# A change to a kernel

A Trainium2 kernel in raw Bass. Each change is traced through the code before it is run; then its result is given, and at the end why.

## The inputs

The reference program's inputs, by name, type and shape:

~~~text
L0_attn_hidden_states: float32 [4, 1024, 128]
L0_attn_W_in: float32 [512, 128]
L0_attn_W_out: float32 [128, 256]
L0_attn_conv_w_fwd: float32 [256, 4]
L0_attn_conv_b_fwd: float32 [256]
L0_attn_Wx_fwd: float32 [96, 256]
L0_attn_Wdt_fwd: float32 [256, 64]
L0_attn_bdt_fwd: float32 [256]
L0_attn_A_log_fwd: float32 [256, 16]
L0_attn_D_fwd: float32 [256]
L0_attn_conv_w_rev: float32 [256, 4]
L0_attn_conv_b_rev: float32 [256]
L0_attn_Wx_rev: float32 [96, 256]
L0_attn_Wdt_rev: float32 [256, 64]
L0_attn_bdt_rev: float32 [256]
L0_attn_A_log_rev: float32 [256, 16]
L0_attn_D_rev: float32 [256]
L0_ffn_weight: float32 [128, 128]
L0_ffn_ln_gamma: float32 [128]
L0_ffn_ln_beta: float32 [128]
~~~

## The kernel

This version passes the check below. Parts that the changes do not touch are left out, as marked.

~~~python
import concourse.bass as bass
from concourse import mybir
from contextlib import ExitStack
BATCH, SEQ, MODEL = 4, 1024, 128
INNER, STATES, TAPS, RANK = 256, 16, 4, 64
P = 128
DT = INNER // P
CHUNK = 512
CHUNKS = SEQ // CHUNK
TT = CHUNK // P
TILES = BATCH * SEQ // P
FWD, REV = 0, 1
GROUPS = ((FWD, 0), (FWD, 1), (REV, 1), (REV, 0))
NG = len(GROUPS)
RING = 4
QUAD, BLOCK = 4, 32
UNITS = STATES // QUAD * INNER // BLOCK // 2
TRANSPOSE_REV, COPY_REV = (4, 5), (5, 6)
FIRST_STAGES = {"silu": 14, "x_dbl": 15}
LATER_STAGES = {"copy x_dbl": 0, "u0": 1, "u1": 2, "take u0": 2, "take u1": 4, "softplus": 5, "dtx": 7}
CONVOLVE = ((9, 10), (8, 10), (9, 11), (6, 8))
CONVOLVE_READ = ((10, 12), (9, 12), (10, 13), (7, 10))
# ... lines 23 to 29 stand in the diff
DA_BANKS = 3
POOL_C = ((1, 3, 6, 8, 11, 13),) * NG
NPC = sum(len(units) for units in POOL_C)
NVC = NG * UNITS - NPC
C_BANKS = 2
LN1_EPS, LN2_EPS, QUANT_EPS, QB = 1e-5, 1e-3, 1e-5, 128.0
ROUND = 1.5 * 2.0 ** 23
# ... lines 37 to 43 left out
def column_block(n, e):
    return slice(BLOCK * (2 * (n % 2) + e), BLOCK * (2 * (n % 2) + e + 1))
def last_of_slot(r):
    return (r // 2) * (UNITS // DT) + 6 + r % 2
def last_of_quad(k):
    return UNITS // DT + 2 * k + 1
def vector_c(b, s, n=0):
    return NVC * b + sum(UNITS - len(POOL_C[i]) for i in range(s)) + sum(m not in POOL_C[s] for m in range(n))
def pool_c(b, s, n=0):
    return NPC * b + sum(len(POOL_C[i]) for i in range(s)) + sum(m in POOL_C[s] for m in range(n))
def build(nc, h, w_in, w_out, conv_w_f, conv_b_f, wx_f, wdt_f, bdt_f, alog_f, d_f,
# ... lines 55 to 59 left out
    REDUCE = bass.bass_isa.ReduceOp
    h_tiles = h.rearrange("b (t p) m -> b p t m", p=P)
    out_tiles = out.rearrange("b (t p) m -> p (b t) m", p=P)
    with ExitStack() as ctx:
        def sb(name, shape, dt=f32):
            return ctx.enter_context(nc.sbuf_tensor(name, shape, dt))
        def pb(name, shape):
            return ctx.enter_context(nc.psum_tensor(name, shape, f32))
        def sem(name):
            return ctx.enter_context(nc.semaphore(name))
        ident = sb("ident", [P, P])
        stack = sb("stack", [P, BLOCK])
        select = sb("select", [P, STATES // QUAD, P])
# ... lines 73 to 82 left out
        a_log = sb("a_log", [P, 2, DT, STATES])
        neg_a = sb("neg_a", [P, DT, QUAD, 2, STATES // QUAD])
# ... lines 85 to 88 left out
        h_in = sb("h_in", [P, SEQ // P, P])
        h_res = sb("h_res", [P, SEQ // P, P])
        PAD = TAPS - 1
        h_t = sb("h_t", [P, PAD + SEQ + PAD])
        silu_z = sb("silu_z", [P, DT, SEQ])
        xs = sb("xs", [P, 2, DT, CHUNK])
        step = sb("step", [P, DT, 2, CHUNK])
        dt, dtx = step[:, :, 0, :], step[:, :, 1, :]
        x_dbl = sb("x_dbl", [P, 2, CHUNK])
# ... lines 98 to 105 stand in the diff
        carry = sb("carry", [P, 2, UNITS])
        y_fwd = sb("y_fwd", [P, DT, CHUNK])
        gated = sb("gated", [P, DT, CHUNK])
        w_scaled = [y_fwd[:, :, :].rearrange("p a (k m) -> p (a k) m", m=P).rearrange("p (k a) m -> p k a m", a=DT),
                    gated[:, :, :].rearrange("p a (k m) -> p (a k) m", m=P).rearrange("p (k a) m -> p k a m", a=DT)]
        resid = sb("resid", [P, TT, P])
        stats = sb("stats", [P, TT, 6])
        mv1 = sb("mv1", [P, TT, 2])
        mv2 = sb("mv2", [P, TT, 2])
        rstd1 = sb("rstd1", [P, TT])
        rstd2 = sb("rstd2", [P, TT])
# ... lines 117 to 123 stand in the diff
        tiny = sb("tiny", [P, 16])
        w_in_raw = ch[:, 0, :, :].rearrange("p a t -> p (a t)")[:, 0:4 * P].rearrange("p (q m) -> p q m", q=4)
# ... lines 126 to 136 stand in the diff
        c_ps = pb("c_ps", [P, 2, CHUNK])
        pre = pb("pre", [P, CHUNK])
        (w_in_in, conv_in, w_raw_in, weights_in, dt_cols_in, cols_in, ident_zero, ident_ready, pads_ready, raw_zero, half_ready, small_dve, select_ready, weights_ps,
         weights_sb, a_ps, a_exp, a_ready, diag_ready, h_in_ready, h_res_ready, ht_ps, ht_sb, z_ps,
         z_raw, silu_z_ready, scaled_ready, w_conv_ps, w_conv_sb, conv_ps, conv_sb, xs_ready, x_dbl_ps, x_dbl_sb,
# ... lines 142 to 148 stand in the diff
             "weights_sb a_ps a_exp a_ready diag_ready h_in_ready h_res_ready ht_ps ht_sb z_ps "
             "z_raw silu_z_ready scaled_ready w_conv_ps w_conv_sb conv_ps conv_sb xs_ready x_dbl_ps x_dbl_sb "
# ... lines 151 to 157 stand in the diff
        step_in = [sem(f"step_in{r}") for r in range(2 * DT)]
        block = ctx.enter_context(nc.Block())
        def following(b, s):
            return (b, s + 1) if s + 1 < NG else (b + 1, 0)
        def before(b, s):
            return (b, s - 1) if s else (b - 1, NG - 1)
        def prepares(prepare, b, s, n, last):
            nxt = following(b, s)
            if not (last and s == NG - 1):
                for stage, step in LATER_STAGES.items():
                    if step == n:
                        prepare(*nxt, stage)
            if not (last and s >= NG - 2):
                for stage, step in FIRST_STAGES.items():
                    if step == n:
                        prepare(*following(*nxt), stage)
        def batches(eng, body):
            for b in range(BATCH):
                body(b, b == 0, b == BATCH - 1)
        def wait_c_product(eng, b, s, n):
            if n in POOL_C[s]:
                eng.wait_ge(ch_pool, pool_c(b, s, n) + 1)
            else:
                eng.wait_ge(ch_vector, vector_c(b, s, n) + 1)
        def chunk_of(s):
            c = GROUPS[s][1]
            return slice(c * CHUNK, (c + 1) * CHUNK)
        def in_scan_order(ap, s):
            return ap if GROUPS[s][0] == FWD else ap[:, ::-1]
        def last_bank(j):
            return (c_ps[:, 0, :], c_ps[:, 1, :], y_ps[:, 0, :], y_ps[:, 1, :],
                    da_ps[:, 0, :], da_ps[:, 1, :], da_ps[:, 2, :], pre[:])[j]
        def last_column(s):
            return CHUNK - 1 if GROUPS[s][0] == FWD else 0
        @block.sync
        def _(sp):
            sp.dma_start(h_in[:], h_tiles[0]).then_inc(h_in_ready, 16)
            sp.dma_start(w_in_raw, w_in.rearrange("(q p) m -> p q m", p=P)).then_inc(w_in_in, 16)
            directions = ((conv_w_f, conv_b_f, wx_f, wdt_f, bdt_f, alog_f, d_f),
                          (conv_w_r, conv_b_r, wx_r, wdt_r, bdt_r, alog_r, d_r))
            def per_channel(tile, source):
                return sp.dma_start(tile, source.rearrange("(a p) -> p a", p=P), allow_slow_non_contiguous=True)
            def load_conv(g, loaded):
                cw, cb = directions[g][:2]
                sp.dma_start(conv_w[:, g], cw.rearrange("(a p) k -> p a k", p=P)).then_inc(loaded, 16)
                per_channel(conv_b[:, g], cb).then_inc(loaded, 16)
            def load_step_weights(g):
                wx, wdt = directions[g][2:4]
                sp.dma_start(wx_raw[0:32, g, :], wx[RANK:RANK + 32, :]).then_inc(weights_in, 16)
                sp.dma_start(wx_raw[32:64, g, :], wx[RANK:RANK + 32, :]).then_inc(weights_in, 16)
                sp.dma_start(wx_raw[64:128, g, :], wx[0:RANK, :]).then_inc(weights_in, 16)
                sp.dma_start(wdt_raw[:, g, :, RANK:], wdt.rearrange("(a p) r -> p a r", p=P)).then_inc(weights_in, 16)
            load_conv(FWD, conv_in)
            sp.dma_start(w_raw[:], w_ffn).then_inc(w_raw_in, 16)
            load_step_weights(FWD)
            load_step_weights(REV)
            sp.dma_start(w_out_raw, w_out).then_inc(weights_in, 16)
            for g in (FWD, REV):
                _, _, _, _, bd, al, d = directions[g]
                per_channel(bdt[:, g], bd).then_inc(dt_cols_in, 16)
                sp.dma_start(a_log[:, g], al.rearrange("(a p) n -> p a n", p=P)).then_inc(dt_cols_in, 16)
                per_channel(d_col[:, g], d).then_inc(dt_cols_in, 16)
            load_conv(REV, cols_in)
            sp.dma_start(gamma_col[:], ln_gamma.rearrange("(p o) -> p o", o=1)).then_inc(cols_in, 16)
            sp.dma_start(beta_col[:], ln_beta.rearrange("(p o) -> p o", o=1)).then_inc(cols_in, 16)
            def tokens_of(b):
                return h_tiles[b] if isinstance(b, int) else h_tiles[bass.ds(b, 1)].rearrange("o p t m -> p (o t) m")
            def store_rows(b, s):
                sp.wait_ge(x_dbl_sb, NG * b + s + 1)
                sp.dma_start(bc_rows[s].rearrange("n c t -> c n t"), x_dbl[0:2 * STATES, s % 2, :]).then_inc(rows_stored, 16)
            def load_step(b, s, r):
                group = NG * b + s
                sp.wait_ge(dtx_ready, group + 1)
                if group:
                    sp.wait_ge(da_ready, 2 * (UNITS * (group - 1) + last_of_slot(r) + 1))
                    sp.wait_ge(dbx_ready, UNITS * (group - 1) + last_of_slot(r) + 1)
                for e in range(2):
                    k = BLOCK * (2 * (r % 2) + e)
                    for i in range(QUAD):
                        sp.dma_start(step_rep[BLOCK * i:BLOCK * (i + 1), r, e], step[k:k + BLOCK, r // 2]).then_inc(step_in[r], 16)
# ... lines 238 to 249 stand in the diff
                    nxt = following(b, s)
# ... lines 251 to 257 stand in the diff
                    if s == 2:
# ... lines 259 to 271 stand in the diff
            load_step(0, 0, 1)
            for k in range(1, STATES // QUAD):
                load_bc(0, 0, k)
# ... lines 275 to 280 stand in the diff
                sp.dma_start(out_tiles[:, tiles, :], z_last[:, tiles, :]).then_inc(stored, 16)
            sp.wait_ge(stored, 16 * BATCH)
        @block.gpsimd
        def _(pool):
            nc.gpsimd.memset(ident[:], 0.0).then_inc(ident_zero, 1)
            pool.wait_ge(ident_zero, 1)
            nc.gpsimd.affine_select(out=ident[:], in_=ident[:], compare_op=ALU.not_equal, fill=1.0, base=0,
                                    pattern=[[-1, P]], channel_multiplier=1).then_inc(ident_ready, 1)
            nc.gpsimd.memset(wdt_raw[:, :, :, 0:RANK], 0.0).then_inc(raw_zero, 1)
            nc.gpsimd.memset(h_t[:, 0:PAD], 0.0).then_inc(pads_ready, 1)
            nc.gpsimd.memset(h_t[:, PAD + SEQ:], 0.0).then_inc(pads_ready, 1)
            nc.gpsimd.memset(half[:], -0.5).then_inc(half_ready, 1)
            pool.wait_ge(half_ready, 1)
            def times_b(b, s, n):
                group, r, k = NG * b + s, slot_of(n), quad_of(n)
                if k == 0:
                    pool.wait_ge(step_in[r], 2 * QUAD * 16 * (group + 1))
                if half_of(n) == 0:
                    pool.wait_ge(bc_in[k], 16 * (group + 1))
# ... lines 300 to 306 stand in the diff
                pool.wait_ge(bc_in[k], 16 * (group + 1))
                pool.wait_ge(scanned, 2 * (UNITS * group + n + 1))
# ... lines 309 to 315 stand in the diff
                nc.gpsimd.tensor_tensor(rstd[:], mv[:, :, 1], half[:, 0:TT], ALU.pow).then_inc(rstd_ready, 1)
            def batch(b, first, last):
                for s in range(NG):
                    for n in range(UNITS):
                        if n - 1 in POOL_C[s]:
                            times_c(b, s, n - 1)
                        if n + B_AHEAD < UNITS:
                            times_b(b, s, n + B_AHEAD)
                        elif not (last and s == NG - 1):
                            times_b(*following(b, s), n + B_AHEAD - UNITS)
                        if s == NG - 1 or (s == 0 and not first):
                            e = 2 * b if s else 2 * b - 1
                            if n == CLOSING["deviation1"]:
                                inverse_deviation(e, mv1, mv1_ready, rstd1, rstd1_ready, LN1_EPS)
                            if n == CLOSING["deviation2"]:
                                inverse_deviation(e, mv2, mv2_ready, rstd2, rstd2_ready, LN2_EPS)
# ... lines 332 to 336 left out
            e = 2 * BATCH - 1
            inverse_deviation(e, mv1, mv1_ready, rstd1, rstd1_ready, LN1_EPS)
            inverse_deviation(e, mv2, mv2_ready, rstd2, rstd2_ready, LN2_EPS)
            pool.wait_ge(max_ready, 2 * BATCH + 1)
            nc.gpsimd.partition_all_reduce(tiny[:, 5:6], tiny[:, 4:5], P, REDUCE.max).then_inc(all_max, 1)
            for c in range(BATCH):
                pool.wait_ge(mv_last_ready, 2 * (c + 1))
                t = slice(c * TILES // BATCH, (c + 1) * TILES // BATCH)
                nc.gpsimd.tensor_tensor(rstd_last[:, t], mv_last[:, t, 1], half[:, t],
                                        ALU.pow).then_inc(rstd_last_ready, 1)
        @block.scalar
        def _(act):
            nc.scalar.preload_act_table_set(SILU)
            def copy_ht(b, c):
                act.wait_ge(ht_ps, CHUNKS * b + c + 1)
                bank = c_ps[:, c, :] if isinstance(b, int) and b == 0 else pre[:]
                nc.scalar.copy(h_t[:, PAD + c * CHUNK:PAD + (c + 1) * CHUNK], bank).then_inc(ht_sb, 1)
            def copy_w_conv(g, half):
                act.wait_ge(w_conv_ps, 2 * g + half + 1)
                bank = y_ps[:, half, :] if g == FWD else pre[:]
                nc.scalar.copy(w_conv[:, g, 2 * half:2 * half + 2, :].rearrange("p k e -> p (k e)"), bank).then_inc(w_conv_sb, 1)
            def copy_z(b, j):
# ... lines 359 to 362 left out
                nc.scalar.copy(silu_z[:, a, c * CHUNK:(c + 1) * CHUNK], pre[:]).then_inc(z_raw, 1)
            def prepare(b, s, stage):
# ... lines 365 to 368 left out
                if stage in ("take conv0", "take conv1"):
                    a = int(stage[-1])
                    act.wait_ge(conv_ps, DT * q + a + 1)
                    if a == 0 and not (isinstance(q, int) and q < 2):
                        act.wait_ge(summed, UNITS * (q - 2) + 1)
                        act.wait_ge(dtx_ready, q - 1)
                    nc.scalar.activation(xs[:, par, a, :], pre[:], ACT.Identity, bias=conv_b[:, g, a:a + 1]).then_inc(conv_sb, 1)
# ... lines 376 to 378 left out
                if stage == "copy x_dbl":
# ... lines 380 to 384 left out
                    nc.scalar.copy(x_dbl[:, par, :], pre[:]).then_inc(x_dbl_sb, 1)
                if stage in ("take u0", "take u1"):
# ... lines 387 to 390 left out
                    bank = c_ps[:, 1, :] if zero and a else pre[:]
                    nc.scalar.activation(u[:, a], bank, ACT.Identity, bias=bdt[:, g, a:a + 1]).then_inc(u_taken, 1)
                if stage == "softplus":
                    act.wait_ge(u_taken, 2 * (q + 1))
                    if q:
                        for k in range(2 * DT):
                            act.wait_ge(step_in[k], 2 * QUAD * 16 * q)
# ... lines 398 to 401 left out
            def silu_of_z(b, c):
                act.wait_ge(z_raw, DT * CHUNKS * (b + 1))
                part = silu_z[:, :, c * CHUNK:(c + 1) * CHUNK]
                nc.scalar.activation(part, part, ACT.Silu).then_inc(silu_z_ready, 1)
            def keep_state(b, s, n):
                act.wait_ge(scanned, DT * (UNITS * (NG * b + s) + n + 1))
                nc.scalar.copy(carry[:, :, n:n + 1],
                               hs[:, n % RING, :, last_column(s):last_column(s) + 1]).then_inc(carried, 1)
# ... lines 410 to 431 stand in the diff
                col = (SEQ * b_e + (1 - h_e) * CHUNK)
                dst = xn_t[:, col:col + CHUNK] if isinstance(col, int) else xn_t[:, bass.ds(col, CHUNK)]
                nc.scalar.activation(dst, pre[:], ACT.Identity,
                                     scale=gamma_col[:], bias=beta_col[:]).then_inc(xn_sb, 1)
            def batch(b, first, last):
                for s in range(NG):
                    group = NG * b + s
                    g, c = GROUPS[s]
                    if not first and s == 0:
                        nc.scalar.preload_act_table_set(EXP)
                    for n in range(UNITS):
# ... lines 443 to 447 left out
                        for half in range(first_half, last_half + 1):
                            unit, e = divmod(half, 2)
                            if half >= DA_BANKS:
                                act.wait_ge(scanned, 2 * UNITS * group + half - DA_BANKS + 1)
                            elif not (first and s == 0):
                                same_bank = max(k for k in range(2 * UNITS) if k % DA_BANKS == half)
                                act.wait_ge(scanned, 2 * UNITS * (group - 1) + same_bank + 1)
                            r, k = slot_of(unit), quad_of(unit)
                            if k == 0 and e == 0:
                                act.wait_ge(step_in[r], 2 * QUAD * 16 * (group + 1))
                            nc.scalar.activation(da_ps[:, half % DA_BANKS, :], dt_rep[:, r, e, :], ACT.Exp,
                                                 scale=neg_a[:, half_of(unit), 2 * (unit % 2) + e, g, k:k + 1]).then_inc(da_ready, 1)
# ... lines 460 to 463 left out
                        if n == CLOSING["save"] and s == 1:
                            act.wait_ge(summed, UNITS * group)
                            nc.scalar.copy(y_fwd[:], y_ps[:]).then_inc(y_saved, 1)
                        if first and s == 0 and n in COPY_REV:
# ... lines 468 to 471 left out
                        if s == 2 and not last:
                            for c in range(CHUNKS):
                                if n == PROJECTIONS_READ[f"h{c}"]:
                                    copy_ht(b + 1, c)
                        if s == NG - 1 or (s == 0 and not first):
                            of, h_e = (b, 0) if s else (b - 1, 1)
                            if n == CLOSING["scale1"]:
# ... lines 479 to 486 stand in the diff
                            if n == CONVOLVE_READ[s][a] and not (last and s >= NG - 2):
                                prepare(*following(*following(b, s)), f"take conv{a}")
                        prepares(prepare, b, s, n, last)
                        if n == FIRST_STAGES["silu"]:
                            if s in (1, 2):
                                silu_of_z(b, 2 - s)
# ... lines 493 to 505 left out
            nc.scalar.activation(neg_a[:].rearrange("p a j g k -> p (a j g k)"), da_ps[:, 0, 0:2 * DT * STATES], ACT.Exp).then_inc(a_exp, 1)
            prepare(0, 1, "take conv0")
            prepare(0, 1, "take conv1")
            prepare(0, 1, "silu")
            nc.scalar.preload_act_table_set(EXP)
            act.wait_ge(a_ready, 1)
# ... lines 512 to 518 stand in the diff
            for c in range(BATCH):
                act.wait_ge(bias_last_ready, c + 1)
                for m in range(per * c, per * (c + 1)):
                    ins = nc.scalar.activation(z_last[:, m, :], z_last[:, m, :], ACT.Identity,
                                               scale=rstd_last[:, m:m + 1], bias=bias_last[:, m:m + 1])
                ins.then_inc(final_ready, 1)
        @block.vector
        def _(dve):
            small = [0]
            def chained(ins):
                small[0] += 1
                ins.then_inc(small_dve, 1)
                dve.wait_ge(small_dve, small[0])
            dve.wait_ge(ident_ready, 1)
            chained(nc.vector.tensor_tensor(stack[:], ident[:, 0:32], ident[:, 32:64], ALU.add))
            chained(nc.vector.tensor_tensor(stack[:], stack[:], ident[:, 64:96], ALU.add))
            nc.vector.tensor_tensor(stack[:], stack[:], ident[:, 96:128], ALU.add).then_inc(select_ready, 1)
            nc.vector.tensor_copy(select[:].rearrange("p k (i d) -> p (k i) d", d=BLOCK),
                                  ident[:, STATES:2 * STATES].unsqueeze(2).to_broadcast([P, STATES, BLOCK])
                                  ).then_inc(select_ready, 1)
            def scale_w_in(g):
                for k in range(TAPS):
                    for a in range(DT):
                        ins = nc.vector.tensor_scalar(w_scaled[g][:, k, a, :], w_in_raw[:, a, :], conv_w[:, g, a, k:k + 1], None,
                                                      ALU.mult)
                    if k % 2:
                        ins.then_inc(scaled_ready, 1)
# ... lines 546 to 552 left out
            def copy_weights():
# ... lines 554 to 558 left out
                nc.vector.tensor_copy(wx_rev_t[:].rearrange("p a m -> p (a m)"), pre[:, 0:DT * P]).then_inc(weights_sb, 1)
# ... lines 560 to 574 left out
            def prepare(b, s, stage):
# ... lines 576 to 578 left out
                if stage == "dtx":
                    dve.wait_ge(dt_ready, q + 1)
                    dve.wait_ge(xs_ready, q + 1)
                    if q:
                        for k in range(2 * DT):
                            dve.wait_ge(step_in[k], 2 * QUAD * 16 * q)
                    nc.vector.tensor_tensor(dtx, dt, xs[:, par], ALU.mult).then_inc(dtx_ready, 1)
            def times_c(b, s, n):
                group = NG * b + s
                dve.wait_ge(c_ps_ready, (UNITS * group + n) // 2 + 1)
                dve.wait_ge(scanned, 2 * (UNITS * group + n + 1))
                if not (group == 0 and n < RING):
                    dve.wait_ge(summed, UNITS * group + n - RING + 1)
                nc.vector.tensor_tensor(ch[:, n % RING], hs[:, n % RING],
                                        c_ps[:, n // 2 % C_BANKS, :].unsqueeze(1).to_broadcast([P, 2, CHUNK]),
                                        ALU.mult).then_inc(ch_vector, 1)
            def gate(b, s):
# ... lines 596 to 598 left out
                if not (isinstance(e, int) and e == 0):
                    dve.wait_ge(o_ps, e)
                nc.vector.tensor_tensor(gated[:], y_ps[:], silu_z[:, :, chunk_of(s)], ALU.mult).then_inc(g_ready, 1)
            def statistics(source):
                for j in range(TT):
                    nc.vector.bn_stats(stats[:, j, :], source[:, j, :]).then_inc(stats_ready, 1)
            def statistics_wait(e, layer):
                dve.wait_ge(stats_ready, 2 * TT * e + TT * (layer + 1))
            def aggregate(mv, mv_ready):
                for j in range(TT):
                    ins = nc.vector.bn_aggr(mv[:, j, :], stats[:, j, :])
                ins.then_inc(mv_ready, 1)
            def add_eps(e, mv, mv_ready, eps):
                dve.wait_ge(mv_ready, 2 * e + 1)
                nc.vector.tensor_scalar(mv[:, :, 1], mv[:, :, 1], eps, None, ALU.add).then_inc(mv_ready, 1)
            def norm_first(b, h_e, n):
                e = 2 * b + h_e
                tile0 = (1 - h_e) * TT
# ... lines 617 to 622 stand in the diff
                    aggregate(mv1, mv1_ready)
                if n == CLOSING["bias1"]:
                    dve.wait_ge(rstd1_ready, e + 1)
                    nc.vector.scalar_tensor_tensor(bias1[:], mv1[:, :, 0], -1.0, rstd1[:],
                                                   ALU.mult, ALU.mult).then_inc(bias1_ready, 1)
                if n == CLOSING["mean2"]:
                    aggregate(mv2, mv2_ready)
                if n == CLOSING["bias2"]:
                    dve.wait_ge(rstd2_ready, e + 1)
                    nc.vector.scalar_tensor_tensor(bias2[:], mv2[:, :, 0], -1.0, rstd2[:],
                                                   ALU.mult, ALU.mult).then_inc(bias2_ready, 1)
            def norm_second(b, h_e, n):
                e = 2 * b + h_e
                if n == CLOSING["residual"]:
                    dve.wait_ge(resid_ready, e + 1)
                    statistics(resid)
                if n == CLOSING["mean1"]:
                    add_eps(e, mv1, mv1_ready, LN1_EPS)
                if n == CLOSING["scale1"]:
                    dve.wait_ge(x1_ready, TT * (e + 1))
                    statistics(xn)
                if n == CLOSING["mean2"]:
                    add_eps(e, mv2, mv2_ready, LN2_EPS)
            def largest(b, h_e):
                e = 2 * b + h_e
                dve.wait_ge(xn_sb, e + 1)
                col = SEQ * b + (1 - h_e) * CHUNK
                slot = part_max[:, e:e + 1] if isinstance(e, int) else part_max[:, bass.ds(e, 1)]
                src = xn_t[:, col:col + CHUNK] if isinstance(col, int) else xn_t[:, bass.ds(col, CHUNK)]
                nc.vector.tensor_reduce(slot, src, X, ALU.max, apply_absolute_value=True).then_inc(max_ready, 1)
            def batch(b, first, last):
                for s in range(NG):
                    group = NG * b + s
                    g, c = GROUPS[s]
                    starts = s in (0, 2)
                    for n in range(UNITS):
                        for layer in range(2):
                            if n == CLOSING[f"mean{layer + 1}"]:
                                if s == NG - 1:
                                    statistics_wait(2 * b, layer)
                                if s == 0 and not first:
                                    statistics_wait(2 * b - 1, layer)
                        for e in range(2):
                            idx = UNITS * group + n
                            dve.wait_ge(da_ready, 2 * idx + e + 1)
                            if e == 0:
                                dve.wait_ge(dbx_ready, idx + 1)
                                if n >= RING:
                                    wait_c_product(dve, b, s, n - RING)
                                elif group:
                                    wait_c_product(dve, *before(b, s), n - RING + UNITS)
# ... lines 674 to 683 left out
                            nc.vector.tensor_tensor_scan(in_scan_order(hs[:, n % RING, e, :], s),
                                                         in_scan_order(da_ps[:, (2 * n + e) % DA_BANKS, :], s),
                                                         in_scan_order(dbx[:, n % RING, e, :], s),
                                                         initial, ALU.mult, ALU.add).then_inc(scanned, 1)
# ... lines 688 to 719 left out
            times_c(BATCH - 1, NG - 1, UNITS - 1)
            gate(BATCH - 1, 3)
            for n in range(UNITS):
                for layer in range(2):
                    if n == CLOSING[f"mean{layer + 1}"]:
                        statistics_wait(2 * BATCH - 1, layer)
                norm_first(BATCH - 1, 1, n)
                norm_second(BATCH - 1, 1, n)
            largest(BATCH - 1, 1)
            gamma, inverse, scale_in, scale_out, scale, limit, minus_limit = (tiny[:, k:k + 1] for k in range(5, 12))
            dve.wait_ge(max_ready, 2 * BATCH)
            nc.vector.tensor_reduce(tiny[:, 4:5], part_max[:], X, ALU.max).then_inc(max_ready, 1)
            dve.wait_ge(all_max, 1)
# ... lines 733 to 735 left out
            def clip(c):
                t = slice(c * CHUNK, (c + 1) * CHUNK)
# ... lines 738 to 746 left out
            chained(nc.vector.tensor_tensor(scale, scale_in, scale_out, ALU.mult))
            for c in range(5, 2 * BATCH):
                clip(c)
            per = TILES // BATCH
            def last_sum(c):
                t0 = c * per
                for i in range(2):
# ... lines 754 to 761 stand in the diff
                    dve.wait_ge(z_ready, j + 1)
                    for m in range(TT):
                        nc.vector.bn_stats(stats_last[:, j * TT + m, :], z_last[:, j * TT + m, :]).then_inc(stats_ready, 1)
                dve.wait_ge(stats_ready, 2 * TT * 2 * BATCH + per * (c + 1))
                for m in range(per):
                    ins = nc.vector.bn_aggr(mv_last[:, t0 + m, :], stats_last[:, t0 + m, :])
                ins.then_inc(mv_last_ready, 1)
# ... lines 769 to 771 left out
            def last_bias(c):
                t = slice(c * per, (c + 1) * per)
# ... lines 774 to 776 left out
            for c in range(BATCH):
# ... lines 778 to 780 left out
            last_bias(BATCH - 1)
        @block.tensor
        def _(pe):
            pe.wait_ge(ident_ready, 1)
            def transpose_scaled(g, half):
                pe.wait_ge(scaled_ready, 2 * g + half + 1)
                bank = y_ps[:, half, :] if g == FWD else pre[:]
                for k in range(2 * half, 2 * half + 2):
                    for a in range(DT):
                        at = ((k % 2) * DT + a) * P
                        ins = nc.tensor.transpose(bank[:, at:at + P], w_scaled[g][:, k, a, :], ident[:])
                ins.then_inc(w_conv_ps, 1)
            def transpose_w_z():
                pe.wait_ge(ht_sb, 2)
                for q in range(DT):
                    ins = nc.tensor.transpose(c_ps[:, 0, q * P:(q + 1) * P], w_in_raw[:, DT + q, :], ident[:])
                ins.then_inc(weights_ps, 1)
            def transpose_weights():
                pe.wait_ge(weights_in, 16 * 9)
                pe.wait_ge(raw_zero, 1)
                for a in range(DT):
                    nc.tensor.transpose(y_ps[:, 1, a * P:(a + 1) * P], w_out_raw[:, a * P:(a + 1) * P], ident[:])
                    ins = nc.tensor.transpose(y_ps[:, 1, (2 + a) * P:(3 + a) * P], wx_raw[:, 0, a * P:(a + 1) * P], ident[:])
                ins.then_inc(weights_ps, 1)
                for g in range(2):
                    for a in range(DT):
                        k = DT * g + a
                        ins = nc.tensor.transpose(da_ps[:, 2, k * P:(k + 1) * P], wdt_raw[:, g, a, :], ident[:])
                ins.then_inc(weights_ps, 1)
                pe.wait_ge(conv_sb, 2)
                for a in range(DT):
                    ins = nc.tensor.transpose(pre[:, a * P:(a + 1) * P], wx_raw[:, 1, a * P:(a + 1) * P], ident[:])
                ins.then_inc(weights_ps, 1)
            def wx_half(g, a):
                return w_mix_t[:, 2 + a, :] if g == FWD else wx_rev_t[:, a, :]
            def transpose_h(b, c):
# ... lines 817 to 824 left out
                for t in range(TT):
                    ins = nc.tensor.transpose(bank[:, t * P:(t + 1) * P], h_in[:, c * TT + t, :], ident[:])
                ins.then_inc(ht_ps, 1)
            def project_z(b, j, first=False):
# ... lines 829 to 837 left out
                nc.tensor.matmul(pre[:], w_z_t[:, a * P:(a + 1) * P],
                                 h_t[:, PAD + c * CHUNK:PAD + (c + 1) * CHUNK], start=True, stop=True).then_inc(z_ps, 1)
            def convolve(b, s, a, pre_before):
# ... lines 841 to 848 left out
                for k in range(TAPS):
                    at = c * CHUNK + (k if g == FWD else 2 * PAD - k)
                    ins = nc.tensor.matmul(pre[:], w_conv[:, g, k, a * P:(a + 1) * P], h_t[:, at:at + CHUNK],
                                           start=k == 0, stop=k == TAPS - 1)
                ins.then_inc(conv_ps, 1)
            def make_x_dbl(b, s, pre_before=None):
# ... lines 855 to 858 left out
                for a in range(DT):
                    ins = nc.tensor.matmul(pre[:], wx_half(g, a), xs[:, s % 2, a, :], start=a == 0, stop=a == DT - 1)
                ins.then_inc(x_dbl_ps, 1)
            def replicate_a():
                pe.wait_ge(dt_cols_in, 16 * 6)
                for i in range(QUAD):
                    for a in range(DT):
                        for j in range(QUAD):
                            at = (QUAD * a + j) * 2 * (STATES // QUAD)
                            ins = nc.tensor.matmul(da_ps[BLOCK * i:BLOCK * (i + 1), 0, at:at + 2 * (STATES // QUAD)],
                                                   ident[:, BLOCK * j:BLOCK * (j + 1)], a_log[:, :, a, i::QUAD],
                                                   start=True, stop=True)
                ins.then_inc(a_ps, 1)
# ... lines 872 to 881 left out
            def broadcast_c(b, s, n):
                group = NG * b + s
                if n == 0:
                    pe.wait_ge(x_dbl_sb, group + 1)
                if n >= 2 * C_BANKS:
                    pe.wait_ge(ch_vector, vector_c(b, s, n - 2 * C_BANKS + 2))
                elif group:
                    pe.wait_ge(ch_vector, vector_c(*before(b, s), n - 2 * C_BANKS + 2 + UNITS))
                nc.tensor.matmul(c_ps[:, n // 2 % C_BANKS, :], select[:, quad_of(n), :], x_dbl[:, s % 2, :],
                                 start=True, stop=True).then_inc(c_ps_ready, 1)
            def add_units(b, s, n):
                wait_c_product(pe, b, s, n)
                wait_c_product(pe, b, s, n + 1)
                for m in (n, n + 1):
                    for e in range(2):
                        ins = nc.tensor.matmul(y_ps[column_block(m, e), half_of(m), :], stack[:], ch[:, m % RING, e, :],
                                               start=False, stop=quad_of(m) == STATES // QUAD - 1 and s != 1)
                    ins.then_inc(summed, 1)
            def start_sum(b, s, first):
                g, c = GROUPS[s]
                if s == 0 and first:
# ... lines 903 to 910 left out
                for a in range(DT):
                    nc.tensor.matmul(y_ps[:, a, :], diag_d[:, g, a, :], xs[:, s % 2, a, :], start=s != 2, stop=False)
                    if s == 3:
                        nc.tensor.matmul(y_ps[:, a, :], ident[:], y_fwd[:, a, :], start=False, stop=False)
            def output_product(b, h_e, last):
                e = 2 * b + h_e
                pe.wait_ge(g_ready, e + 1)
                if h_e == 0 and last:
                    pe.wait_ge(u_taken, 2 * NG * BATCH)
                elif h_e == 0:
                    pe.wait_ge(u_taken, 2 * (NG * (b + 1) + 1))
                elif last:
                    pe.wait_ge(xn_sb, e)
                else:
                    pe.wait_ge(u_taken, 2 * (NG * (b + 1) + 2))
                for t in range(TT):
                    for a in range(DT):
                        ins = nc.tensor.matmul(pre[:, t * P:(t + 1) * P], gated[:, a, t * P:(t + 1) * P],
                                               w_mix_t[:, a, :], start=a == 0, stop=a == DT - 1)
                ins.then_inc(o_ps, 1)
            def transpose_norm(b, h_e):
                e = 2 * b + h_e
                pe.wait_ge(xn_ready, TT * (e + 1))
                if isinstance(b, int) and b == BATCH - 1:
                    pe.wait_ge(resid_ready, e + 1)
                elif h_e == 0:
                    pe.wait_ge(conv_sb, DT * (NG * (b + 1) + 2))
# ... lines 938 to 944 stand in the diff
                               (ht_sb, CHUNKS * (b + 2)), (resid_ready, 2 * b + 1))
                before_x_dbl = ((xn_sb, 2 * b) if not first else None, None, None, (xn_sb, 2 * b + 1))
                for s in range(NG):
                    for n in range(UNITS):
                        if n % 2 == 0:
                            broadcast_c(b, s, n)
                        if not (last and s == NG - 1):
# ... lines 952 to 954 left out
                        for a in range(DT):
                            if n == CONVOLVE[s][a] and not (last and s >= NG - 2):
                                convolve(*following(*following(b, s)), a, before_conv[s])
                        if s == NG - 1 or (s == 0 and not first):
                            of, h_e = (b, 0) if s else (b - 1, 1)
                            if n == CLOSING["output"]:
                                output_product(of, h_e, last and s == NG - 1)
                            if n == CLOSING["transpose"]:
                                transpose_norm(of, h_e)
                        if first and s == 0 and n in TRANSPOSE_REV:
                            half = TRANSPOSE_REV.index(n)
                            pe.wait_ge(*((w_conv_sb, 2 + half) if half else (u_taken, 2 * 2)))
                            transpose_scaled(REV, half)
                        for j in range(DT * CHUNKS):
                            if n == PROJECTIONS[f"z{j}"] and s == j // 2:
                                project_z(b, j, first)
                        if s == 2 and not last:
# ... lines 972 to 974 left out
                        if n == FIRST_STAGES["x_dbl"] and not (last and s >= NG - 2):
                            make_x_dbl(*following(*following(b, s)), before_x_dbl[s])
                        if n == 1 and NG * b + s:
                            add_units(*before(b, s), UNITS - 2)
                        if n == CLOSING["start sum"]:
                            start_sum(b, s, first)
# ... lines 981 to 1004 left out
            pe.wait_ge(xn_sb, 2 * BATCH)
            for j in range(2 * BATCH):
                pe.wait_ge(clipped, j + 1)
                bank = last_bank(j)
                for t in range(TT):
                    k = (j * TT + t) * P
                    ins = nc.tensor.matmul(bank[:, t * P:(t + 1) * P], xn_t[:, k:k + P], w_q[:], start=True, stop=True)
                ins.then_inc(out_ps, 1)
# ... lines 1013 to 1030 left out
~~~

## The check

Each version is built for the chip and then run in the instruction-level simulator with its race detector on. The run must end, and the outputs must be finite and agree with the reference within bounds. A version can fail by a data race, a semaphore race, a deadlock, NaN or inf, wrong values, a read of memory that it has not written, or a refusal by the build. The simulator fills memory that was never written with NaN and refuses most reads of bytes that still belong to an earlier tile. The race detector takes semaphore waits and drains, with what follows from them, as order. Queue order serves between TensorE's matmuls and transposes, except in the row-tile case below; on another engine it does not order a compute instruction's write after an earlier compute instruction's read, whatever the distance. It also counts as data races, when nothing orders them, two engines on one PSUM bank and 32-partition quadrant, reads included; two matmuls from different row tiles of one tiling mode into one bank and quadrant; and two Pool instructions in which different Q7 cores both read or both write the same 16 partitions, the cores being counted from each operand's start partition. A wait on an engine's compute instruction covers its earlier compute instructions. Most reads of SBUF or PSUM bytes last written under another tensor's name are refused, padding included.

## Change 1, to the kernel above

~~~diff
--- before.py
+++ after.py
@@ -23,7 +23,7 @@
 PROJECTIONS = {"z0": 5, "z1": 7, "z2": 4, "z3": 6, "h0": 4, "h1": 6}
 PROJECTIONS_READ = {"z0": 6, "z1": 8, "z2": 5, "z3": 7, "h0": 5, "h1": 8}
 CLOSING = {"save": 3, "start sum": 3, "gate": 2, "output": 4, "residual": 5, "mean1": 6, "deviation1": 6,
-           "bias1": 7, "scale1": 8, "statistics2": 8, "mean2": 9, "deviation2": 9, "keep": 9,
+           "bias1": 7, "scale1": 8, "statistics2": 8, "mean2": 9, "deviation2": 9,
            "bias2": 10, "scale2": 11, "transpose": 12, "affine": 14, "largest": 14}
 EXPS_AHEAD = 1
 B_AHEAD = 3
@@ -98,8 +98,8 @@
         u = sb("u", [P, DT, CHUNK])
         step_rep = sb("step_rep", [P, 2 * DT, 2, 2, CHUNK])
         dt_rep, dtx_rep = step_rep[:, :, :, 0, :], step_rep[:, :, :, 1, :]
-        bc_rep = sb("bc_rep", [P, STATES // QUAD, 2, CHUNK])
-        b_rep, c_rep = bc_rep[:, :, 0, :], bc_rep[:, :, 1, :]
+        bc_rep = sb("bc_rep", [P, 2, STATES // QUAD, 2, CHUNK])
+        b_rep, c_rep = bc_rep[:, :, :, 0, :], bc_rep[:, :, :, 1, :]
         dbx = sb("dbx", [P, RING, DT, CHUNK])
         hs = sb("hs", [P, RING, DT, CHUNK])
         ch = sb("ch", [P, RING, DT, CHUNK])
@@ -117,7 +117,6 @@
         bias1 = sb("bias1", [P, TT])
         bias2 = sb("bias2", [P, TT])
         xn = sb("xn", [P, TT, P])
-        x1 = sb("x1", [P, TILES, P])
         xn_t = sb("xn_t", [P, TILES * P])
         part_max = sb("part_max", [P, TILES // TT])
         half = sb("half", [P, TILES])
@@ -126,11 +125,13 @@
         w_out_raw = ch[:, 1, 0, 0:INNER]
         wx_raw = ch[:, 1, 1, :].rearrange("p (g e) -> p g e", g=2)
         wdt_raw = ch[:, 2, 0, :].rearrange("p (g a r) -> p g a r", g=2, a=DT)
+        x1_last = dbx[:, :, :, :].rearrange("p a b t -> p (a b t)").rearrange("p (j m) -> p j m", m=P)
         z_last = hs[:, :, :, :].rearrange("p a b t -> p (a b t)").rearrange("p (j m) -> p j m", m=P)
         stats_last = ch[:, 0, 0, 0:TILES * 6].rearrange("p (j s) -> p j s", s=6)
         mv_last = ch[:, 0, 1, 0:TILES * 2].rearrange("p (j s) -> p j s", s=2)
         rstd_last = ch[:, 1, 0, 0:TILES]
         bias_last = ch[:, 1, 1, 0:TILES]
+        x1_rows = nc.dram_tensor("x1_rows", (P, TILES, P), f32).ap()
         bc_rows = nc.dram_tensor("bc_rows", (NG, STATES, 2, CHUNK), f32).ap()
         y_ps = pb("y_ps", [P, DT, CHUNK])
         da_ps = pb("da_ps", [P, DA_BANKS, CHUNK])
@@ -142,7 +143,7 @@
          u_ps, u_taken, dt_ready, dtx_ready,
          rows_stored, dbx_ready, da_ready, scanned, carried, c_ps_ready, ch_vector,
          ch_pool, summed, y_saved, g_ready, o_ps, resid_ready, stats_ready, mv1_ready,
-         rstd1_ready, bias1_ready, x1_ready, x1_kept, mv2_ready, rstd2_ready, bias2_ready, xn_ready, xn_ps, xn_sb, max_ready, all_max,
+         rstd1_ready, bias1_ready, x1_ready, x1_stored, x1_in, mv2_ready, rstd2_ready, bias2_ready, xn_ready, xn_ps, xn_sb, max_ready, all_max,
          w_sum, w_sum_all, wq_ready, bias_last_ready, clipped, out_ps, z_ready, mv_last_ready,
          rstd_last_ready, final_ready, stored) = [sem(n) for n in (
              "w_in_in conv_in w_raw_in weights_in dt_cols_in cols_in ident_zero ident_ready pads_ready raw_zero half_ready small_dve select_ready weights_ps "
@@ -151,7 +152,7 @@
              "u_ps u_taken dt_ready dtx_ready "
              "rows_stored dbx_ready da_ready scanned carried c_ps_ready ch_vector "
              "ch_pool summed y_saved g_ready o_ps resid_ready stats_ready mv1_ready "
-             "rstd1_ready bias1_ready x1_ready x1_kept mv2_ready rstd2_ready bias2_ready xn_ready xn_ps xn_sb max_ready all_max "
+             "rstd1_ready bias1_ready x1_ready x1_stored x1_in mv2_ready rstd2_ready bias2_ready xn_ready xn_ps xn_sb max_ready all_max "
              "w_sum w_sum_all wq_ready bias_last_ready clipped out_ps z_ready mv_last_ready "
              "rstd_last_ready final_ready stored").split()]
         bc_in = [sem(f"bc_in{k}") for k in range(STATES // QUAD)]
@@ -238,12 +239,19 @@
             def load_bc(b, s, k):
                 group = NG * b + s
                 sp.wait_ge(rows_stored, 16 * (group + 1))
-                if group:
-                    sp.wait_ge(dbx_ready, UNITS * (group - 1) + last_of_quad(k) + 1)
-                    sp.wait_ge(ch_pool, pool_c(*before(b, s), last_of_quad(k) + 1))
+                if group >= 2:
+                    sp.wait_ge(dbx_ready, UNITS * (group - 1))
+                    sp.wait_ge(ch_pool, pool_c(*before(b, s)))
                 rows = bc_rows[s, QUAD * k:QUAD * (k + 1)].rearrange("n c t -> n (c t)")
-                sp.dma_start(bc_rep[:, k].rearrange("p c t -> p (c t)"),
+                sp.dma_start(bc_rep[:, s % 2, k].rearrange("p c t -> p (c t)"),
                              rows.unsqueeze(1).to_broadcast([QUAD, BLOCK, 2 * CHUNK])).then_inc(bc_in[k], 16)
+            def x1_tiles(e):
+                tile = TILES // BATCH * (e // 2) + (1 - e % 2) * TT
+                return slice(tile, tile + TT)
+            def store_x1(b, h_e):
+                e = 2 * b + h_e
+                sp.wait_ge(x1_ready, TT * (e + 1))
+                sp.dma_start(x1_rows[:, x1_tiles(e), :], xn[:]).then_inc(x1_stored, 16)
             def batch(b, first, last):
                 for s in range(NG):
                     group = NG * b + s
@@ -251,7 +259,6 @@
                     if group:
                         load_step(b, s, 2)
                         load_step(b, s, 3)
-                        load_bc(b, s, 3)
                     if s == 0 and not last:
                         sp.wait_ge(ht_ps, CHUNKS * (b + 1))
                         sp.dma_start(h_in[:], tokens_of(b + 1)).then_inc(h_in_ready, 16)
@@ -259,13 +266,16 @@
                         if not first:
                             sp.wait_ge(resid_ready, CHUNKS * b)
                         sp.dma_start(h_res[:], tokens_of(b)).then_inc(h_res_ready, 16)
-                    if last and s == NG - 1:
-                        return
-                    store_rows(*nxt)
-                    load_step(*nxt, 0)
-                    load_step(*nxt, 1)
-                    for k in range(STATES // QUAD - 1):
-                        load_bc(*nxt, k)
+                    if not (last and s == NG - 1):
+                        store_rows(*nxt)
+                        for k in range(STATES // QUAD):
+                            load_bc(*nxt, k)
+                        load_step(*nxt, 0)
+                        load_step(*nxt, 1)
+                    if s == NG - 1:
+                        store_x1(b, 0)
+                    if s == 0 and not first:
+                        store_x1(b - 1, 1)
             store_rows(0, 0)
             load_bc(0, 0, 0)
             load_step(0, 0, 0)
@@ -275,6 +285,11 @@
             for r in (2, 3):
                 load_step(0, 0, r)
             batches(sp, batch)
+            sp.wait_ge(scanned, 2 * UNITS * NG * BATCH)
+            sp.wait_ge(x1_stored, 16 * (2 * BATCH - 1))
+            kept = slice(0, TILES - 2 * TT), slice(TILES - TT, TILES)
+            for tiles in kept:
+                sp.dma_start(x1_last[:, tiles, :], x1_rows[:, tiles, :]).then_inc(x1_in, 16)
             for c in range(BATCH):
                 sp.wait_ge(final_ready, c + 1)
                 tiles = slice(c * TILES // BATCH, (c + 1) * TILES // BATCH)
@@ -300,7 +315,7 @@
                 if not (group == 0 and n < RING):
                     pool.wait_ge(scanned, 2 * (UNITS * group + n - RING + 1))
                 nc.gpsimd.tensor_tensor(dbx[:, n % RING], dtx_rep[:, r],
-                                        b_rep[:, k, :].unsqueeze(1).to_broadcast([P, 2, CHUNK]),
+                                        b_rep[:, s % 2, k, :].unsqueeze(1).to_broadcast([P, 2, CHUNK]),
                                         ALU.mult).then_inc(dbx_ready, 1)
             def times_c(b, s, n):
                 group, k = NG * b + s, quad_of(n)
@@ -309,7 +324,7 @@
                 if not (group == 0 and n < RING):
                     pool.wait_ge(summed, UNITS * group + n - RING + 1)
                 nc.gpsimd.tensor_tensor(ch[:, n % RING], hs[:, n % RING],
-                                        c_rep[:, k, :].unsqueeze(1).to_broadcast([P, 2, CHUNK]),
+                                        c_rep[:, s % 2, k, :].unsqueeze(1).to_broadcast([P, 2, CHUNK]),
                                         ALU.mult).then_inc(ch_pool, 1)
             def inverse_deviation(e, mv, mv_ready, rstd, rstd_ready, eps):
                 pool.wait_ge(mv_ready, 2 * (e + 1))
@@ -410,22 +425,18 @@
             def normalise(b_e, h_e):
                 e = 2 * b_e + h_e
                 act.wait_ge(bias1_ready, e + 1)
+                if e:
+                    act.wait_ge(x1_stored, 16 * e)
                 for j in range(TT):
                     nc.scalar.activation(xn[:, j, :], resid[:, j, :], ACT.Identity, scale=rstd1[:, j:j + 1],
                                          bias=bias1[:, j:j + 1]).then_inc(x1_ready, 1)
             def normalise_again(b_e, h_e):
                 e = 2 * b_e + h_e
-                act.wait_ge(x1_kept, e + 1)
+                act.wait_ge(x1_ready, TT * (e + 1))
                 act.wait_ge(bias2_ready, e + 1)
                 for j in range(TT):
-                    nc.scalar.activation(xn[:, j, :], xn[:, j, :], ACT.Identity, scale=rstd2[:, j:j + 1],
+                    nc.scalar.activation(resid[:, j, :], xn[:, j, :], ACT.Identity, scale=rstd2[:, j:j + 1],
                                          bias=bias2[:, j:j + 1]).then_inc(xn_ready, 1)
-            def keep_x1(b_e, h_e):
-                e = 2 * b_e + h_e
-                act.wait_ge(x1_ready, TT * (e + 1))
-                tile = (SEQ // P) * b_e + (1 - h_e) * TT
-                dst = x1[:, tile:tile + TT, :] if isinstance(tile, int) else x1[:, bass.ds(tile, TT), :]
-                nc.scalar.copy(dst, xn[:]).then_inc(x1_kept, 1)
             def norm_out(b_e, h_e):
                 e = 2 * b_e + h_e
                 act.wait_ge(xn_ps, e + 1)
@@ -479,8 +490,6 @@
                                 normalise(of, h_e)
                             if n == CLOSING["scale2"]:
                                 normalise_again(of, h_e)
-                            if n == CLOSING["keep"]:
-                                keep_x1(of, h_e)
                             if n == CLOSING["affine"]:
                                 norm_out(of, h_e)
                         for a in range(DT):
@@ -512,7 +521,6 @@
             act.wait_ge(cols_in, 16 * 4)
             batches(act, batch)
             normalise(BATCH - 1, 1)
-            keep_x1(BATCH - 1, 1)
             normalise_again(BATCH - 1, 1)
             norm_out(BATCH - 1, 1)
             per = TILES // BATCH
@@ -617,6 +625,8 @@
                 if n == CLOSING["residual"]:
                     dve.wait_ge(h_res_ready, 16 * (b + 1))
                     dve.wait_ge(o_ps, e + 1)
+                    if e:
+                        dve.wait_ge(xn_ps, e)
                     nc.vector.tensor_tensor(resid[:], pre[:].rearrange("p (t m) -> p t m", t=TT),
                                             h_res[:, tile0:tile0 + TT, :], ALU.add).then_inc(resid_ready, 1)
                 if n == CLOSING["mean1"]:
@@ -754,8 +764,12 @@
                     j = 2 * c + i
                     dve.wait_ge(out_ps, j + 1)
                     t = slice(j * TT, (j + 1) * TT)
+                    last = j == 2 * BATCH - 2
+                    if not last:
+                        dve.wait_ge(x1_in, 16 * 2)
+                    kept = xn[:] if last else x1_last[:, t, :]
                     nc.vector.scalar_tensor_tensor(z_last[:, t, :].rearrange("p t m -> p (t m)"), last_bank(j),
-                                                   scale, x1[:, t, :].rearrange("p t m -> p (t m)"),
+                                                   scale, kept.rearrange("p t m -> p (t m)"),
                                                    ALU.mult, ALU.add).then_inc(z_ready, 1)
                 for i in range(2):
                     j = 2 * c + i
@@ -938,7 +952,7 @@
                 else:
                     pe.wait_ge(conv_sb, DT * (NG * (b + 1) + 3))
                 for t in range(TT):
-                    ins = nc.tensor.transpose(pre[:, t * P:(t + 1) * P], xn[:, t, :], ident[:])
+                    ins = nc.tensor.transpose(pre[:, t * P:(t + 1) * P], resid[:, t, :], ident[:])
                 ins.then_inc(xn_ps, 1)
             def batch(b, first, last):
                 before_conv = ((z_raw, DT * CHUNKS * b + 2), (z_raw, DT * CHUNKS * (b + 1)),
~~~

### Trace

1. Diff, hunk by hunk.
- `CLOSING` loses "keep".
- `bc_rep` becomes [P, 2, 4, 2, 512], and its views gain a parity axis.
- `x1` (SBUF) is removed. `x1_last` becomes a view of `dbx`, and `x1_rows` is a new DRAM tensor.
- Semaphore `x1_kept` goes; `x1_stored` and `x1_in` come.
- `load_bc` has new waits and writes `bc_rep[:, s % 2, k]`. `store_x1` is new.
- The sync `batch` loads all four quads of the next group before `load_step(*nxt, 0)`, then stores x1.
- The sync tail loads `x1_last` from `x1_rows`.
- Pool `times_b` and `times_c` index `s % 2`.
- ACT `normalise` waits on `x1_stored`. `normalise_again` writes `resid`. `keep_x1` is gone.
- DVE `norm_first` waits `xn_ps >= e` before writing `resid`.
- `last_sum` reads `xn` for j = 6 and `x1_last` otherwise.
- PE `transpose_norm` reads `resid`.

2. Space. `bc_rep` goes from 4·2·512·4 = 16384 to 32768 bytes per partition. `x1` was 32·128·4 = 16384 bytes. The net change is zero. `dbx` holds 4·2·512 = 4096 values per partition, equal to 32·128 for `x1_last`.

3. Are all tiles of x1 stored before being read back? `x1_tiles(e)` gives e=0: 4..7, e=1: 0..3, e=5: 16..19, e=6: 28..31. e=7 would be 24..27 and is never stored. The tail loads 0..23 and 28..31, all written, after `sp.wait_ge(x1_stored, 16 * (2 * BATCH - 1))` = 112, seven full stores. j = 6 covers tiles 24..27 and takes `xn`, which holds e=7 because `normalise_again` no longer overwrites it. DVE waited `x1_ready` 4·8 in `norm_second`. This is covered.

4. May the tail load overwrite `dbx`? It waits `scanned` 2·16·4·4 = 512, every scan. Each scan waited `dbx_ready`, so Pool's writes precede. `x1_in` has two increments of 16 and DVE waits for 32, the full sum. The bytes carry the name `dbx` throughout.

5. `xn`, write after read. `normalise(e)` follows three readers. The store of e-1 is covered by `act.wait_ge(x1_stored, 16 * e)`. ACT's own read in `normalise_again(e-1)` is not covered by queue order, but `xn_ready` -> PE transposes -> `xn_ps` >= e -> DVE `dve.wait_ge(xn_ps, e)` -> ... -> `bias1_ready` e+1 -> ACT closes it. DVE's `bn_stats` of e-1 precedes that same `bias1_ready`.

6. `resid`. ACT's write at e follows its own reads in `normalise(e)`, closed by `act.wait_ge(x1_ready, TT * (e + 1))`, and DVE's statistics, closed through `bias2_ready`. DVE's next write waits for `xn_ps`, which follows both the PE read and the ACT writes.

7. Can `store_x1` block the queue for ever? At group 3 the sync engine reaches it after `load_step(*nxt, 1)`, which needs unit 7. `x1_ready` comes from ACT at n = 8. Slots 2 and 3 of group 3 were loaded at the start of that section, and slots 0 and 1 of group 4 before the store. `normalise(1)` in group 4 needs only store 0. Only one `x1_stored` DMA is in flight at a time, because store e+1 waits for `x1_ready` of e+1, which itself follows `x1_stored` 16·(e+1). No cycle appears.

8. `bc_rep` contents. Group g uses parity g % 2, since NG is even. The load for g >= 2 waits `dbx_ready` 16·(g-1), all B products through g-2, and `pool_c(*before(b, s))`, all Pool C products through g-2. The bytes of the parity being replaced are free.

9. What else did the removed waits order? The old `dbx_ready` wait named `last_of_quad(k)` of group g-1. That product follows Pool's `bc_in[k]` wait for g-1, so the old load of g-1 had landed and been waited for before the load of g was issued. `bc_in[k]` still has no parity: one semaphore per k. Can two loads now be in flight on `bc_in[3]`?

10. First trip, by hand. Before `batches`, sync issues load_bc(0,0,1..3) and load_step 2 and 3. In group 0's section it waits `ht_ps` 2, issues the `h_in` load, then `store_rows(0, 1)` waits `x_dbl_sb` >= 2, and `load_bc(0, 1, k)` waits `rows_stored` >= 32. With group = 1 there is no `dbx_ready` or `ch_pool` wait. Nothing on sync waits on `bc_in`.

11. Does `x_dbl_sb` >= 2 imply that load_bc(0,0,3) landed? "copy x_dbl" is step 0, so ACT makes it at n = 0 of group 0. With one unit of exps ahead, ACT's furthest printed wait there would be for half 3: `scanned` >= 1, the first scan. That scan needs `dbx_ready` 1, hence Pool unit 0 and `bc_in[0]` >= 16. Units 0 and 1 are quad 0. Quad 3 is first awaited at unit 6. The inner waits of "copy x_dbl" are left out, but the x_dbl matmul and `rows_stored` concern neither `bc_in` nor later dbx units. Quads 1, 2 and 3 have no order.

12. Middle trip, g = 5. Section 4 waits `dbx_ready` for group 3 (unit 15), then `x_dbl_sb` >= 6, then in `load_bc` `dbx_ready` >= 64, which is group 3 complete. Pool's wait `bc_in[3]` >= 80 belongs to unit 6 of group 4, later than all of these. load_bc for groups 4 and 5 can both be outstanding on `bc_in[3]`.

13. Does the shared DMA queue supply the order? The Trainium skill's DMA page says that completion is not FIFO per issuing engine, and that two in-flight DMAs sharing one semaphore can satisfy a wait before the first has landed. Pool's `pool.wait_ge(bc_in[k], 16 * (group + 1))`, with group 0 and k = 3, waits for 16, which increments of load 0 and load 1 can reach together. The two DMAs write different parities, so their writes do not clash. The fault lies in the wait. If it passes early, Pool may read unlanded `bc_rep` bytes as a consequence.

14. Weighing. The x1 route closes by `x1_stored`, `xn_ps` and the full `x1_in` count. The double-buffered `bc_rep` keeps a single counter per quad, while the wait that kept its loads one at a time is gone. The missing order exists on every schedule from group 1 onward, for k = 1..3. The forecast is a semaphore race on `bc_in[k]`, found in the first batch before any value goes wrong. The remaining doubt is whether a hidden ACT wait adds order.

Verdict before the run: it fails with a semaphore race (chance of passing: 17 in 100).

### Result

The version failed with a semaphore race.

~~~text
SemaphoreRace: SP (I-127) increments semaphore 177:bc_in0 from 16 to 32 and is not ordered after Pool (I-1100)'s wait for it >= 16, which can be met by SP (I-79) (incremented it to 16) and also by this update: on hardware the wait may pass after either.
~~~

## Trying a fix

Step 13 found this. SP I-127, likely group 1's quad 0 load, takes `bc_in0` from 16 to 32, unordered after Pool I-1100's wait for 16, which I-79 meets. Step 11 left out quad 0, though `times_c` awaits `bc_in[0]` again. Each parity needs its own counters.

~~~diff
--- before.py
+++ after.py
@@ -156,5 +156,5 @@
              "w_sum w_sum_all wq_ready bias_last_ready clipped out_ps z_ready mv_last_ready "
              "rstd_last_ready final_ready stored").split()]
-        bc_in = [sem(f"bc_in{k}") for k in range(STATES // QUAD)]
+        bc_in = [[sem(f"bc_in{p}_{k}") for k in range(STATES // QUAD)] for p in range(2)]
         step_in = [sem(f"step_in{r}") for r in range(2 * DT)]
         block = ctx.enter_context(nc.Block())
@@ -245,5 +245,5 @@
                 rows = bc_rows[s, QUAD * k:QUAD * (k + 1)].rearrange("n c t -> n (c t)")
                 sp.dma_start(bc_rep[:, s % 2, k].rearrange("p c t -> p (c t)"),
-                             rows.unsqueeze(1).to_broadcast([QUAD, BLOCK, 2 * CHUNK])).then_inc(bc_in[k], 16)
+                             rows.unsqueeze(1).to_broadcast([QUAD, BLOCK, 2 * CHUNK])).then_inc(bc_in[s % 2][k], 16)
             def x1_tiles(e):
                 tile = TILES // BATCH * (e // 2) + (1 - e % 2) * TT
@@ -312,5 +312,5 @@
                     pool.wait_ge(step_in[r], 2 * QUAD * 16 * (group + 1))
                 if half_of(n) == 0:
-                    pool.wait_ge(bc_in[k], 16 * (group + 1))
+                    pool.wait_ge(bc_in[s % 2][k], 16 * (group // 2 + 1))
                 if not (group == 0 and n < RING):
                     pool.wait_ge(scanned, 2 * (UNITS * group + n - RING + 1))
@@ -320,5 +320,5 @@
             def times_c(b, s, n):
                 group, k = NG * b + s, quad_of(n)
-                pool.wait_ge(bc_in[k], 16 * (group + 1))
+                pool.wait_ge(bc_in[s % 2][k], 16 * (group // 2 + 1))
                 pool.wait_ge(scanned, 2 * (UNITS * group + n + 1))
                 if not (group == 0 and n < RING):
~~~

Group g now increments a counter last used by g-2. Its load waits for `dbx_ready` 16·(g-1) and every Pool C product through g-2, so both kinds of Pool wait on that counter precede it. NG is even, so 16·(group // 2 + 1) counts exactly. Four more semaphores, from about 177 upward, should stay under 256. The x1 route could still hide a second fault, but its printed waits close. Chance of passing: 86 in 100.

The patched version passed the check.

The run confirms that one counter per parity and quad removes the race with no new fault, though the patched version was not run on a chip. The patch cures the fault and keeps the double buffer, at the price of four semaphores. A wait in `load_bc` from group 1 on, for Pool's `times_b` waits of the previous group on that quad, would also order the counts, but would give up the run-ahead. Step 11 does treat quad 0: it takes unit 0's wait for ordered. Separate counters are also not the only cure: a wait on sync for the previous load's full count on `bc_in[k]`, before the next load of that quad, would order the increments too.

## Why change 1 failed

The deciding rule is behind the message: where a `>=` wait counts a DMA's increment, an increment that the wait does not count must be ordered after that wait, or after the increments that the wait does count. Here it was ordered after neither. In the passing kernel, `if group:` with `dbx_ready ... last_of_quad(k) + 1` and `ch_pool ... last_of_quad(k) + 1` held each load behind Pool's previous waits on that semaphore.

On a chip the values could come out wrong (not run). The Trainium skill's DMA page says two in-flight DMAs sharing a semaphore can fill the count before the first lands. Pool could then multiply unlanded rows. For quad 0 the report means that I-127's increment is not ordered after I-79's either.

The trace in hindsight. Steps 9, 10, 12 and 13 decided it: the removed wait, the missing wait for group 1, two loads outstanding, then the shared count. Step 11 limits the gap with "Quads 1, 2 and 3 have no order", and step 14 repeats "for k = 1..3". The message names quad 0's semaphore, so k = 0 is open too. Step 11's order through the first scan is also false: had it held, I-127 would come after unit 0's wait, and so after the increment of I-79 that this wait counted, and quad 0 would not race at all. The step took that order from exp lines that are left out. Besides unit 0's wait, Pool waits for `bc_in[0]` >= 16 again in `times_b` for unit 1 and in `times_c` for units 1 and 8. The result settles the doubt over a hidden ACT wait: none closes the reported race. The patched version keeps the x1 route unchanged and passes, which supports steps 3 to 7.

To carry over. When a DMA target is double-buffered and its reuse wait is relaxed by one round, check every wait on the completion semaphore, including repeated ones for the same value. Two loads may now share a counter that the old wait kept to one at a time. Each later increment needs an order after the wait or after the increments that the wait counted; either one is enough.
